# DLRM tower: one table moved from on-chip lookup to gather after the first block, table splitting done in halves, pair units emptied by two engines, finer waits in the MLP layers

A Trainium2 kernel in raw Bass, reviewed for correctness before it was run.

## The reference

~~~python
import numpy as np
import jax
import jax.numpy as jnp
def _softmax(x, axis=-1):
    return jax.nn.softmax(x, axis=axis)
def _gelu(x):
    return jax.nn.gelu(x, approximate=True)
def _silu(x):
    return jax.nn.silu(x)
def _sigmoid(x):
    return jax.nn.sigmoid(x)
def _layernorm(x, axis=-1, eps=1e-05):
    m = jnp.mean(x, axis=axis, keepdims=True)
    v = jnp.var(x, axis=axis, keepdims=True)
    return (x - m) / jnp.sqrt(v + eps)
def _scatter_add(tgt, idx, src, axis=0):
    return tgt.at[idx].add(src)
def _segment_sum(src, seg, n):
    return jax.ops.segment_sum(src, seg, n)
kernel_name = 'mk_dlrm_tower_d1_rec_r8_c86f00'
def setup_inputs(seed: int=0):
    np.random.seed(seed)
    _w = jnp.asarray
    def _rec_inputs():
        import jax
        import jax.numpy as jnp
        _tk = jax.random.key(seed)
        ids = jnp.stack([jax.random.randint(jax.random.fold_in(_tk, 200 + f), (2048,), 0, v, jnp.int32) for f, v in enumerate([1250, 125000, 1000, 1000, 1250, 12500, 1000, 12500, 1000, 1000, 1000, 12500, 1000, 1250, 1000, 1000, 12500, 12500, 12500, 1250, 1250, 12500, 1250, 12500, 1000, 1000])], axis=1)
        tbl_0 = 0.05 * jax.random.normal(jax.random.fold_in(_tk, 500 + 0), (1250, 128), jnp.float32)
        tbl_1 = 0.05 * jax.random.normal(jax.random.fold_in(_tk, 500 + 1), (125000, 128), jnp.float32)
        tbl_2 = 0.05 * jax.random.normal(jax.random.fold_in(_tk, 500 + 2), (1000, 128), jnp.float32)
        tbl_3 = 0.05 * jax.random.normal(jax.random.fold_in(_tk, 500 + 3), (1000, 128), jnp.float32)
        tbl_4 = 0.05 * jax.random.normal(jax.random.fold_in(_tk, 500 + 4), (1250, 128), jnp.float32)
        tbl_5 = 0.05 * jax.random.normal(jax.random.fold_in(_tk, 500 + 5), (12500, 128), jnp.float32)
        tbl_6 = 0.05 * jax.random.normal(jax.random.fold_in(_tk, 500 + 6), (1000, 128), jnp.float32)
        tbl_7 = 0.05 * jax.random.normal(jax.random.fold_in(_tk, 500 + 7), (12500, 128), jnp.float32)
        tbl_8 = 0.05 * jax.random.normal(jax.random.fold_in(_tk, 500 + 8), (1000, 128), jnp.float32)
        tbl_9 = 0.05 * jax.random.normal(jax.random.fold_in(_tk, 500 + 9), (1000, 128), jnp.float32)
        tbl_10 = 0.05 * jax.random.normal(jax.random.fold_in(_tk, 500 + 10), (1000, 128), jnp.float32)
        tbl_11 = 0.05 * jax.random.normal(jax.random.fold_in(_tk, 500 + 11), (12500, 128), jnp.float32)
        tbl_12 = 0.05 * jax.random.normal(jax.random.fold_in(_tk, 500 + 12), (1000, 128), jnp.float32)
        tbl_13 = 0.05 * jax.random.normal(jax.random.fold_in(_tk, 500 + 13), (1250, 128), jnp.float32)
        tbl_14 = 0.05 * jax.random.normal(jax.random.fold_in(_tk, 500 + 14), (1000, 128), jnp.float32)
        tbl_15 = 0.05 * jax.random.normal(jax.random.fold_in(_tk, 500 + 15), (1000, 128), jnp.float32)
        tbl_16 = 0.05 * jax.random.normal(jax.random.fold_in(_tk, 500 + 16), (12500, 128), jnp.float32)
        tbl_17 = 0.05 * jax.random.normal(jax.random.fold_in(_tk, 500 + 17), (12500, 128), jnp.float32)
        tbl_18 = 0.05 * jax.random.normal(jax.random.fold_in(_tk, 500 + 18), (12500, 128), jnp.float32)
        tbl_19 = 0.05 * jax.random.normal(jax.random.fold_in(_tk, 500 + 19), (1250, 128), jnp.float32)
        tbl_20 = 0.05 * jax.random.normal(jax.random.fold_in(_tk, 500 + 20), (1250, 128), jnp.float32)
        tbl_21 = 0.05 * jax.random.normal(jax.random.fold_in(_tk, 500 + 21), (12500, 128), jnp.float32)
        tbl_22 = 0.05 * jax.random.normal(jax.random.fold_in(_tk, 500 + 22), (1250, 128), jnp.float32)
        tbl_23 = 0.05 * jax.random.normal(jax.random.fold_in(_tk, 500 + 23), (12500, 128), jnp.float32)
        tbl_24 = 0.05 * jax.random.normal(jax.random.fold_in(_tk, 500 + 24), (1000, 128), jnp.float32)
        tbl_25 = 0.05 * jax.random.normal(jax.random.fold_in(_tk, 500 + 25), (1000, 128), jnp.float32)
        _rk = jax.random.fold_in(_tk, 7)
        r_dense_features = -0.000292821 + 1.00034 * jax.random.normal(jax.random.fold_in(_rk, 101), (2048, 128), jnp.float32)
        W_top1 = 0.0405887 * jax.random.normal(jax.random.fold_in(_tk, 801), (607, 512), jnp.float32)
        W_top2 = 0.0441942 * jax.random.normal(jax.random.fold_in(_tk, 802), (512, 256), jnp.float32)
        W_top3 = 0.0625 * jax.random.normal(jax.random.fold_in(_tk, 803), (256, 1), jnp.float32)
        b_top1 = jnp.zeros((512,), jnp.float32)
        b_top2 = jnp.zeros((256,), jnp.float32)
        return (r_dense_features, ids, tbl_0, tbl_1, tbl_2, tbl_3, tbl_4, tbl_5, tbl_6, tbl_7, tbl_8, tbl_9, tbl_10, tbl_11, tbl_12, tbl_13, tbl_14, tbl_15, tbl_16, tbl_17, tbl_18, tbl_19, tbl_20, tbl_21, tbl_22, tbl_23, tbl_24, tbl_25, W_top1, b_top1, W_top2, b_top2, W_top3)
    r_dense_features, ids, tbl_0, tbl_1, tbl_2, tbl_3, tbl_4, tbl_5, tbl_6, tbl_7, tbl_8, tbl_9, tbl_10, tbl_11, tbl_12, tbl_13, tbl_14, tbl_15, tbl_16, tbl_17, tbl_18, tbl_19, tbl_20, tbl_21, tbl_22, tbl_23, tbl_24, tbl_25, W_top1, b_top1, W_top2, b_top2, W_top3 = _rec_inputs()
    def _L0_rec_setup():
        import jax, jax.numpy as jnp
        import numpy as np
        F = 26
        _TRIU_I, _TRIU_J = np.triu_indices(F + 1, k=1)
        key = jax.random.key(seed)
        k1, k2 = jax.random.split(key)
        B, D = (4096, 128)
        dense_features = jax.random.normal(k1, (B, D), dtype=jnp.float32)
        sparse_features = jax.random.normal(k2, (B, F, D), dtype=jnp.float32)
        return {'dense_features': dense_features, 'sparse_features': sparse_features}
    _L0_rec_all = _L0_rec_setup()
    _L0_rec_in = {k: v for k, v in _L0_rec_all.items() if k in ()}
    del _L0_rec_all
    return {'r_dense_features': r_dense_features, 'ids': ids, 'tbl_0': tbl_0, 'tbl_1': tbl_1, 'tbl_2': tbl_2, 'tbl_3': tbl_3, 'tbl_4': tbl_4, 'tbl_5': tbl_5, 'tbl_6': tbl_6, 'tbl_7': tbl_7, 'tbl_8': tbl_8, 'tbl_9': tbl_9, 'tbl_10': tbl_10, 'tbl_11': tbl_11, 'tbl_12': tbl_12, 'tbl_13': tbl_13, 'tbl_14': tbl_14, 'tbl_15': tbl_15, 'tbl_16': tbl_16, 'tbl_17': tbl_17, 'tbl_18': tbl_18, 'tbl_19': tbl_19, 'tbl_20': tbl_20, 'tbl_21': tbl_21, 'tbl_22': tbl_22, 'tbl_23': tbl_23, 'tbl_24': tbl_24, 'tbl_25': tbl_25, 'W_top1': W_top1, 'b_top1': b_top1, 'W_top2': W_top2, 'b_top2': b_top2, 'W_top3': W_top3}
def reference(r_dense_features, ids, tbl_0, tbl_1, tbl_2, tbl_3, tbl_4, tbl_5, tbl_6, tbl_7, tbl_8, tbl_9, tbl_10, tbl_11, tbl_12, tbl_13, tbl_14, tbl_15, tbl_16, tbl_17, tbl_18, tbl_19, tbl_20, tbl_21, tbl_22, tbl_23, tbl_24, tbl_25, W_top1, b_top1, W_top2, b_top2, W_top3):
    import jax
    import jax.numpy as jnp
    def _L0_rec_ref(dense_features, sparse_features):
        import jax, jax.numpy as jnp
        import numpy as np
        F = 26
        _TRIU_I, _TRIU_J = np.triu_indices(F + 1, k=1)
        combined = jnp.concatenate([dense_features[:, None, :], sparse_features], axis=1)
        interactions = jnp.einsum('bfd,bgd->bfg', combined, combined)
        interactions_flat = interactions[:, _TRIU_I, _TRIU_J]
        return jnp.concatenate([dense_features, interactions_flat], axis=1)
    e = jnp.stack([tbl_0[ids[:, 0]], tbl_1[ids[:, 1]], tbl_2[ids[:, 2]], tbl_3[ids[:, 3]], tbl_4[ids[:, 4]], tbl_5[ids[:, 5]], tbl_6[ids[:, 6]], tbl_7[ids[:, 7]], tbl_8[ids[:, 8]], tbl_9[ids[:, 9]], tbl_10[ids[:, 10]], tbl_11[ids[:, 11]], tbl_12[ids[:, 12]], tbl_13[ids[:, 13]], tbl_14[ids[:, 14]], tbl_15[ids[:, 15]], tbl_16[ids[:, 16]], tbl_17[ids[:, 17]], tbl_18[ids[:, 18]], tbl_19[ids[:, 19]], tbl_20[ids[:, 20]], tbl_21[ids[:, 21]], tbl_22[ids[:, 22]], tbl_23[ids[:, 23]], tbl_24[ids[:, 24]], tbl_25[ids[:, 25]]], axis=1)
    z = _L0_rec_ref(r_dense_features, e)
    z = z.reshape(z.shape[0], -1)
    h = jnp.concatenate([z, r_dense_features], axis=1)
    h = jnp.maximum(h @ W_top1 + b_top1, 0.0)
    h = jnp.maximum(h @ W_top2 + b_top2, 0.0)
    y = h @ W_top3
    return y
_drawn_inputs = setup_inputs
def setup_inputs(seed=0):
    import zlib
    import numpy as np
    out = dict(_drawn_inputs(seed))
    spreads = {'b_top1': (0.0, 0.1), 'b_top2': (0.0, 0.1)}
    factors = {}
    for name, (base, spread) in spreads.items():
        noise = np.random.default_rng([zlib.crc32(name.encode()), seed]).standard_normal(out[name].shape)
        drawn = base * np.exp(spread * noise) if base else spread * noise
        out[name] = jnp.asarray(drawn.astype(out[name].dtype))
    for name, factor in factors.items():
        out[name] = (out[name] * factor).astype(out[name].dtype)
    return out
~~~

## The kernel before

This version passed the check below.

~~~python
from contextlib import ExitStack
import concourse.bass as bass
from concourse import mybir
F32 = mybir.dt.float32
F16 = mybir.dt.float16
BF16 = mybir.dt.bfloat16
I32 = mybir.dt.int32
ACT = mybir.ActivationFunctionType
ALU = mybir.AluOpType
P = 128
KEPT = (2, 3, 8, 9, 25)
RESIDENT = KEPT + (10, 14, 24)
def dlrm_tower(nc, dense, ids, ids_t, tables, w1, b1, w2, b2, w3, out):
    batch, d_emb = dense.shape
    n_tab = len(tables)
    NF = n_tab + 1
    NP = NF * (NF - 1) // 2
    TILES = batch // P
    TPB = 4
    BLOCKS = TILES // TPB
    COLS = TPB * P
    J = 4
    U = P // J
    GP = 32 * (J - 1) + NF
    H1, H2 = w2.shape
    C1, C2 = H1 // P, H2 // P
    ZC = 3
    ZK = NP // ZC
    assert d_emb == P and ZK * ZC == NP and w1.shape[0] == 2 * P + NP
    TQ = 4
    turned = [f for f in range(NF) if f - 1 not in KEPT]
    FILLS = []
    for f in turned:
        if FILLS and len(FILLS[-1]) < TQ and FILLS[-1][-1] == f - 1:
            FILLS[-1].append(f)
        else:
            FILLS.append([f])
    T_FILLS = len(FILLS)
    FIRST_FILLS = [[f for f in fs if f - 1 not in RESIDENT] for fs in FILLS]
    assert all(fs[-1] - fs[0] == len(fs) - 1 for fs in FIRST_FILLS)
    SLOT = {f: i for i, f in enumerate(turned)}
    GQ = 4
    G_FILLS = U // GQ
    NR, NK = len(RESIDENT), len(KEPT)
    V = tables[RESIDENT[0]].shape[0]
    V_C = -(-V // P)
    V_K = V // V_C
    HALVES = 2
    HC = V_C // HALVES
    assert all(tables[r].shape[0] == V for r in RESIDENT) and V_K * V_C == V and HC * HALVES == V_C
    assert V <= 2048
    A_UNITS = -(-(NF - 1) // TQ)
    UNITS = [("rows", i) for i in range(A_UNITS)] + [("pairs", i) for i in range(ZC)] \
        + [("layer1", i) for i in range(C1)] + [("layer2", i) for i in range(C2)] + [("layer3", 0)]
    NU = len(UNITS)
    ROWS_DONE, PAIRS_DONE, L1_DONE, L2_DONE = A_UNITS, A_UNITS + ZC, A_UNITS + ZC + C1, NU - 1
    W_BANKS = 3
    UNIT_ENGINE = ["V" if k in ("rows", "pairs") else "S" for k, _ in UNITS]
    def emptied_by(engine, n):
        return sum(e == engine for e in UNIT_ENGINE[:n])
    def lookup(o, count):
        plan = [("I", o + 2)] if o + 2 < count else []
        if count == NR:
            plan += [("M", o + 1)] if o + 1 < NR else []
            plan += [("R", o + 2)] if o + 2 < NR else []
        if o + 1 < count:
            plan += [("H", o + 1, h) for h in range(HALVES)]
        return plan + [("O", o)]
    def body_steps():
        plan = []
        for k in range(G_FILLS):
            if k < T_FILLS:
                plan.append(("T", 0, k))
            plan.append(("G", -1, k))
            if k == G_FILLS - 3:
                plan += [("I", 0), ("I", 1)] + [("H", 0, h) for h in range(HALVES)]
        for k in range(max(NK, T_FILLS, A_UNITS)):
            if k < A_UNITS:
                plan.append(("W", k))
            if k < NK:
                plan += lookup(k, NK)
            if k < T_FILLS:
                plan.append(("T", 1, k))
        later = list(range(A_UNITS, NU))
        for t in range(TPB - 1):
            for k in range(G_FILLS):
                if t + 2 < TPB and k < T_FILLS:
                    plan.append(("T", t + 2, k))
                plan.append(("G", t, k))
                if k % 2 == 1 and later:
                    plan.append(("W", later.pop(0)))
        assert not later
        return plan + [("D",)]
    def first_steps():
        plan = [("I", 0), ("I", 1), ("R", 0), ("M", 0), ("R", 1)] + [("H", 0, h) for h in range(HALVES)]
        for k in range(NR):
            plan += lookup(k, NR)
            if k >= NR - T_FILLS:
                plan.append(("T", 0, k - (NR - T_FILLS)))
        for t in range(TPB - 1):
            for k in range(G_FILLS):
                if k < T_FILLS:
                    plan.append(("T", t + 1, k))
                plan.append(("G", t, k))
        return plan + [("D",)]
    FIRST, BODY = first_steps(), body_steps()
    LAST = [("G", -1, k) for k in range(G_FILLS)] + [("W", n) for n in range(NU)]
    with ExitStack() as ctx:
        def sb(name, shape, dt=F32):
            return ctx.enter_context(nc.sbuf_tensor(name, shape, dt))
        def bank(name):
            return ctx.enter_context(nc.psum_tensor(name, [P, 512], F32))
        def sem(name):
            return ctx.enter_context(nc.semaphore(name))
        idx = sb("idx", [P, TPB, n_tab], I32)
        rows = sb("rows", [P, TPB, len(turned), P])
        emb_t = sb("emb_t", [P, TPB, P, 32])
        dense_t = sb("dense_t", [P, COLS])
        gram = sb("gram", [P, TPB * U, NF])
        h1_pairs = sb("h1_pairs", [P, C1 * COLS])
        pair_rows = h1_pairs[:, 0:J * NP].rearrange("p (j z) -> p j z", j=J)
        h1 = h1_pairs[:].rearrange("p (c n) -> p c n", c=C1)
        h2_pairs = sb("h2_pairs", [P, ZC * COLS])
        pair_cols = h2_pairs[0:ZK, :].rearrange("p (c n) -> p c n", c=ZC)
        h2 = h2_pairs[:, 0:C2 * COLS].rearrange("p (c n) -> p c n", c=C2)
        w1z = sb("w1z", [ZK, ZC, H1])
        w1d = sb("w1d", [P, H1])
        w2s = sb("w2s", [P, C1, H2])
        w3s = sb("w3s", [P, C2])
        b1s = sb("b1s", [P, C1])
        b2s = sb("b2s", [P, C2])
        y = sb("y", [1, COLS])
        ident = sb("ident", [P, P])
        parts_sb = sb("parts", [V_K, NR - 2, 3 * V_C * P], BF16)
        parts = [parts_sb[:, r, :] for r in range(NR - 2)] \
            + [x[0:V_K, 0:3 * V_C * P // 2].bitcast(BF16) for x in (h1_pairs, h2_pairs)]
        parts = [x.rearrange("p (i c d) -> p i c d", i=3, c=V_C) for x in parts]
        onehot = sb("onehot", [V_K, HALVES, HC, COLS], BF16)
        ids_row = sb("ids_row", [P, 2, COLS], I32)
        ids_f16 = sb("ids_f16", [P, 2, COLS], F16)
        row_i32 = sb("row_i32", [V_K, V_C], I32)
        row_f32 = sb("row_f32", [V_K, V_C])
        scratch = gram[:].rearrange("p s b -> p (s b)")
        table_in = [scratch[0:V_K, i * V_C * P:(i + 1) * V_C * P] for i in range(2)]
        rest = scratch[0:V_K, 2 * V_C * P:3 * V_C * P]
        w1_second = h1_pairs[:, C1 * COLS - H1:]
        assert 3 * V_C * P // 2 <= min(ZC * COLS, C1 * COLS - H1)
        assert TPB * U * NF >= 3 * V_C * P
        t_bank = [bank(f"t_bank{i}") for i in range(2)]
        g_bank = [bank(f"g_bank{i}") for i in range(2)]
        w_bank = [bank(f"w_bank{i}") for i in range(W_BANKS)]
        o_bank = bank("o_bank")
        idx_loaded = [sem(f"idx_loaded{t}") for t in range(TPB)]
        dense_loaded = [sem(f"dense_loaded{t}") for t in range(TPB)]
        gathered = [[sem(f"gathered{t}_{k}") for k in range(T_FILLS)] for t in range(TPB)]
        rows_free = sem("rows_free")
        weights_loaded = sem("weights_loaded")
        table_loaded = [sem(f"table_loaded{i}") for i in range(2)]
        high_made = sem("high_made")
        rest_made = sem("rest_made")
        mid_made = sem("mid_made")
        low_made = sem("low_made")
        ids_loaded = [sem(f"ids_loaded{i}") for i in range(2)]
        ids_turned = sem("ids_turned")
        numbers_made = sem("numbers_made")
        row_ready = sem("row_ready")
        onehot_made = sem("onehot_made")
        onehot_used = sem("onehot_used")
        looked_up = sem("looked_up")
        lookup_by_s = sem("lookup_by_s")
        ident_zeroed = sem("ident_zeroed")
        ident_ready = sem("ident_ready")
        pad_zeroed = sem("pad_zeroed")
        w1d_ready = sem("w1d_ready")
        transposed = sem("transposed")
        emb_by_v = sem("emb_by_v")
        emb_by_s = sem("emb_by_s")
        dense_t_ready = sem("dense_t_ready")
        multiplied = sem("multiplied")
        gram_by_v = sem("gram_by_v")
        gram_by_s = sem("gram_by_s")
        unit_filled = sem("unit_filled")
        unit_by_v = sem("unit_by_v")
        unit_by_s = sem("unit_by_s")
        stored = sem("stored")
        NT = TPB * T_FILLS
        NG = TPB * G_FILLS
        assert T_FILLS % 2 == 0 and NG % 2 == 0
        N_WEIGHTS = 7
        dense_tiles = dense.rearrange("(p n) d -> p n d", n=TILES)
        ids_tiles = ids.rearrange("(p n) f -> p n f", n=TILES)
        out_tiles = out.rearrange("(p n) one -> p (n one)", n=TILES)
        def gathers(b, k):
            return (len([f for f in FIRST_FILLS[k] if f > 0])) + len([f for f in FILLS[k] if f > 0]) * b
        def lookups(b, o, first):
            return o if first else NR - NK + NK * b + o
        def slot_loads(b, o, first):
            if first:
                return o // 2 + 1
            per_block = len(range(o % 2, NK, 2))
            return len(range(o % 2, NR, 2)) - per_block + per_block * b + o // 2 + 1
        def blocks(eng, body):
            body(0, FIRST)
            with eng.Fori(1, BLOCKS) as b:
                body(b, BODY)
            body(BLOCKS, LAST)
        block = ctx.enter_context(nc.Block())
        @block.sync
        def _(sp):
            def load_idx(b, t):
                sp.dma_start(idx[:, t, :], ids_tiles[:, bass.ds(b * TPB + t, 1), :].rearrange("p n f -> p (n f)")
                             ).then_inc(idx_loaded[t], 16)
            def load_dense(b, t):
                sp.dma_start(rows[:, t, 0, :], dense_tiles[:, bass.ds(b * TPB + t, 1), :].rearrange("p n d -> p (n d)")
                             ).then_inc(dense_loaded[t], 16)
            def load_tile(b, t):
                sp.wait_ge(transposed, NT * (b - 1) + T_FILLS * (t + 1))
                load_idx(b, t)
                load_dense(b, t)
            def load_ids(b, o, first=False):
                if not first or o >= 2:
                    sp.wait_ge(ids_turned, lookups(b, max(o - 1, 0), first))
                row = ids_t[RESIDENT[o]:RESIDENT[o] + 1, bass.ds(COLS * b, COLS)]
                sp.dma_start(ids_row[:, o % 2, :], row.partition_broadcast(P).rearrange("p o n -> p (o n)")
                             ).then_inc(ids_loaded[o % 2], 16)
            def load_table(r):
                if r >= 2:
                    sp.wait_ge(low_made, r - 1)
                sp.dma_start(table_in[r % 2], tables[RESIDENT[r]].rearrange("(q c) d -> q (c d)", c=V_C)
                             ).then_inc(table_loaded[r % 2], 16)
            load_idx(0, 0)
            for r in range(2):
                load_table(r)
                load_ids(0, r, True)
            for t in range(1, TPB):
                load_idx(0, t)
            for r in range(2, NR):
                load_table(r)
                load_ids(0, r, True)
                if r - 2 < TPB:
                    load_dense(0, r - 2)
            for dst, src in (
                (w1z[:], w1[P:P + NP, :].rearrange("(c p) n -> p c n", p=ZK)),
                (w1d[:], w1[0:P, :]), (w1_second, w1[P + NP:, :]),
                (w2s[:], w2.rearrange("(p c) n -> p c n", c=C1)),
                (w3s[:], w3.rearrange("(p c) one -> p (c one)", c=C2)),
                (b1s[:], b1.rearrange("(p c) -> p c", c=C1)),
                (b2s[:], b2.rearrange("(p c) -> p c", c=C2)),
            ):
                sp.dma_start(dst, src).then_inc(weights_loaded, 16)
            with sp.Fori(1, BLOCKS) as b:
                load_tile(b, 0)
                load_ids(b, 0)
                load_ids(b, 1)
                for t in range(1, TPB):
                    load_tile(b, t)
                for o in range(2, NK):
                    load_ids(b, o)
            sp.wait_ge(stored, 16 * BLOCKS)
        @block.gpsimd
        def _(pool):
            def gather_block(b, again, ts=range(TPB)):
                for t in ts:
                    pool.wait_ge(idx_loaded[t], 16 * (b + 1))
                    for k in range(T_FILLS):
                        if again:
                            pool.wait_ge(transposed, NT * (b - 1) + T_FILLS * t + k + 1)
                            pool.sem_inc(rows_free, 1)
                        for f in FILLS[k] if again else FIRST_FILLS[k]:
                            if f > 0:
                                nc.gpsimd.indirect_dma_start(
                                    rows[:, t, SLOT[f], :], None, tables[f - 1],
                                    bass.IndirectOffsetOnAxis(ap=idx[:, t, f - 1:f], axis=0),
                                ).then_inc(gathered[t][k], 16)
            nc.gpsimd.iota(row_i32[:], pattern=[[1, V_C]], base=0, channel_multiplier=V_C).then_inc(numbers_made, 1)
            nc.gpsimd.memset(ident[:], 0.0).then_inc(ident_zeroed, 1)
            pool.wait_ge(ident_zeroed, 1)
            nc.gpsimd.affine_select(out=ident[:], in_=ident[:], compare_op=ALU.not_equal, fill=1.0,
                                    base=0, pattern=[[-1, P]], channel_multiplier=1).then_inc(ident_ready, 1)
            gather_block(0, False)
            with pool.Fori(1, BLOCKS) as b:
                gather_block(b, True)
        @block.tensor
        def _(pe):
            def transposes(b, t, k, first):
                n = T_FILLS * t + k
                if k == 0:
                    pe.wait_ge(dense_loaded[t], 16 * (b + 1))
                pe.wait_ge(gathered[t][k], 16 * gathers(b, k))
                if n >= 2 or not first:
                    pe.wait_ge(emb_by_s if n % 2 else emb_by_v, NT // 2 * b + n // 2)
                for i, f in enumerate(FIRST_FILLS[k] if first else FILLS[k]):
                    last = nc.tensor.transpose(t_bank[n % 2][:, i * P:(i + 1) * P], rows[:, t, SLOT[f], :], ident[:])
                last.then_inc(transposed, 1)
            def products(b, t, k, first):
                m = G_FILLS * t + k
                if k == 0:
                    n = T_FILLS * (t + 1)
                    pe.wait_ge(emb_by_v, NT // 2 * b + n // 2)
                    pe.wait_ge(emb_by_s, NT // 2 * b + n // 2)
                    if t == 0:
                        pe.wait_ge(lookup_by_s, lookups(b, NR if first else NK, first))
                if not (first and m < 2):
                    pe.wait_ge(gram_by_v, NG * b + m - 1)
                    pe.wait_ge(gram_by_s, NG * b + m - 1)
                for i in range(GQ):
                    group = emb_t[:, t % TPB, J * (GQ * k + i):J * (GQ * k + i + 1), :]
                    last = nc.tensor.matmul(g_bank[m % 2][0:GP, i * J * NF:(i + 1) * J * NF],
                                            group.rearrange("p j f -> p (j f)")[:, 0:GP], group[:, :, 0:NF],
                                            start=True, stop=True)
                last.then_inc(multiplied, 1)
            def select(b, o, first):
                if first:
                    pe.wait_ge(low_made, o + 1)
                if not first or o > 0:
                    pe.wait_ge(lookup_by_s, lookups(b, o, first))
                for h in range(HALVES):
                    pe.wait_ge(onehot_made, HALVES * lookups(b, o, first) + h + 1)
                    for c in range(HC):
                        for part in range(3):
                            last = nc.tensor.matmul(o_bank[:], parts[o][:, part, HC * h + c, :], onehot[:, h, c, :],
                                                    start=(h == c == part == 0),
                                                    stop=(h == HALVES - 1 and c == HC - 1 and part == 2))
                    if h < HALVES - 1:
                        last.then_inc(onehot_used, 1)
                last.then_inc(looked_up, 1)
            def unit(b, n):
                kind, i = UNITS[n]
                to = w_bank[n % W_BANKS]
                done = b - 1
                if n == 0:
                    pe.wait_ge(unit_by_s, emptied_by("S", NU) * done + 1)
                if n >= W_BANKS:
                    last_fill = n - W_BANKS
                    if UNIT_ENGINE[last_fill] == "V":
                        pe.wait_ge(unit_by_v, emptied_by("V", NU) * done + emptied_by("V", last_fill + 1))
                    else:
                        pe.wait_ge(unit_by_s, emptied_by("S", NU) * done + emptied_by("S", last_fill + 1) + 1)
                if kind == "rows":
                    if i == 0:
                        pe.wait_ge(gram_by_v, NG * b)
                        pe.wait_ge(gram_by_s, NG * b)
                    for q, a in enumerate(range(TQ * i, min(TQ * i + TQ, NF - 1))):
                        last = nc.tensor.transpose(to[:, q * P:q * P + GP], gram[0:GP, :, a], ident[0:GP, 0:GP])
                elif kind == "pairs":
                    if i == 0:
                        pe.wait_ge(unit_by_v, emptied_by("V", NU) * done + emptied_by("V", ROWS_DONE))
                    for j in range(J):
                        last = nc.tensor.transpose(to[0:ZK, j * P:(j + 1) * P],
                                                   pair_rows[:, j, i * ZK:(i + 1) * ZK], ident[:])
                elif kind == "layer1":
                    if i == 0:
                        pe.wait_ge(unit_by_v, emptied_by("V", NU) * done + emptied_by("V", PAIRS_DONE))
                        pe.wait_ge(dense_t_ready, b)
                    cols = slice(i, H1, C1)
                    nc.tensor.matmul(to[:], w1d[:, cols], dense_t[:], start=True, stop=False)
                    for c in range(ZC):
                        last = nc.tensor.matmul(to[:], w1z[:, c, cols], pair_cols[:, c, :],
                                                start=False, stop=(c == ZC - 1))
                elif kind == "layer2":
                    if i == 0:
                        pe.wait_ge(unit_by_s, emptied_by("S", NU) * done + emptied_by("S", L1_DONE) + 1)
                    for c in range(C1):
                        last = nc.tensor.matmul(to[:], w2s[:, c, i:H2:C2], h1[:, c, :],
                                                start=(c == 0), stop=(c == C1 - 1))
                else:
                    pe.wait_ge(unit_by_s, emptied_by("S", NU) * done + emptied_by("S", L2_DONE) + 1)
                    for c in range(C2):
                        last = nc.tensor.matmul(to[0:1, :], w3s[:, c:c + 1], h2[:, c, :],
                                                start=(c == 0), stop=(c == C2 - 1))
                last.then_inc(unit_filled, 1)
            def body(b, plan):
                first = plan is FIRST
                for kind, *at in plan:
                    if kind == "T":
                        transposes(b, *at, first)
                    elif kind == "G":
                        if first and at == [0, 0]:
                            pe.wait_ge(pad_zeroed, 1)
                        products(b, *at, first)
                    elif kind == "O":
                        select(b, *at, first)
                    elif kind == "W":
                        unit(b, *at)
                if first:
                    pe.wait_ge(weights_loaded, 16 * N_WEIGHTS)
                    pe.wait_ge(w1d_ready, 1)
            pe.wait_ge(ident_ready, 1)
            blocks(pe, body)
        def empty_tile_bank(eng, b, t, k, first):
            n = T_FILLS * t + k
            fs = FIRST_FILLS[k] if first else FILLS[k]
            eng.wait_ge(transposed, NT * b + n + 1)
            src = t_bank[n % 2][:, 0:len(fs) * P].rearrange("p (f s) -> p s f", f=len(fs))
            return emb_t[:, t, :, fs[0]:fs[-1] + 1], src
        def gram_part(m, t, k, j):
            q = slice(32 * j, min(32 * j + 32, GP))
            src = g_bank[m % 2][:, 0:GQ * J * NF].rearrange("p (g j b) -> p g j b", g=GQ, j=J)
            s = U * (t % TPB) + GQ * k
            return gram[q, s:s + GQ, :], src[q, :, j, :]
        def unit_bank(eng, b, n):
            eng.wait_ge(unit_filled, NU * (b - 1) + n + 1)
            return w_bank[n % W_BANKS]
        @block.vector
        def _(dve):
            def flat(r, i):
                return parts[r][:, i].rearrange("p c d -> p (c d)")
            def cut_rest(r):
                dve.wait_ge(high_made, r + 1)
                if r > 0:
                    dve.wait_ge(low_made, r)
                nc.vector.tensor_tensor(rest, table_in[r % 2], flat(r, 0), ALU.subtract).then_inc(rest_made, 1)
            def cut_low(r):
                dve.wait_ge(mid_made, r + 1)
                nc.vector.tensor_tensor(flat(r, 2), rest, flat(r, 1), ALU.subtract).then_inc(low_made, 1)
            def one_hot(b, o, h, first):
                if h == 0:
                    dve.wait_ge(ids_turned, lookups(b, o, first) + 1)
                if not first or o > 0:
                    if h < HALVES - 1:
                        dve.wait_ge(onehot_used, lookups(b, o, first))
                    else:
                        dve.wait_ge(looked_up, lookups(b, o, first))
                for c in range(HC):
                    at = HC * h + c
                    last = nc.vector.tensor_scalar(onehot[:, h, c, :], ids_f16[0:V_K, o % 2, :],
                                                   row_f32[:, at:at + 1], None, ALU.is_equal)
                last.then_inc(onehot_made, 1)
            dve.wait_ge(numbers_made, 1)
            nc.vector.tensor_copy(row_f32[:], row_i32[:]).then_inc(row_ready, 1)
            nc.vector.memset(emb_t[:, :, :, NF:], 0.0).then_inc(pad_zeroed, 1)
            dve.wait_ge(row_ready, 1)
            def body(b, plan):
                first = plan is FIRST
                for kind, *at in plan:
                    if kind == "T":
                        t, k = at
                        if (T_FILLS * t + k) % 2 == 0:
                            if not first and t == k == 0:
                                dve.wait_ge(dense_t_ready, b)
                            dst, src = empty_tile_bank(dve, b, t, k, first)
                            nc.vector.tensor_copy(dst, src).then_inc(emb_by_v, 1)
                    elif kind == "G":
                        t, k = at
                        m = G_FILLS * t + k
                        dve.wait_ge(multiplied, NG * b + m + 1)
                        for j in (0, 1):
                            last = nc.vector.tensor_copy(*gram_part(m, t, k, j))
                        last.then_inc(gram_by_v, 1)
                    elif kind == "R":
                        cut_rest(*at)
                    elif kind == "M":
                        cut_low(*at)
                    elif kind == "H":
                        one_hot(b, *at, first)
                    elif kind == "W" and UNIT_ENGINE[at[0]] == "V":
                        work, i = UNITS[at[0]]
                        src = unit_bank(dve, b, at[0])
                        if work == "rows":
                            for q, a in enumerate(range(TQ * i, min(TQ * i + TQ, NF - 1))):
                                first_pair = a * NF - a * (a + 1) // 2
                                block_a = src[:, q * P:(q + 1) * P].rearrange("p (j b) -> p j b", j=J)
                                last = nc.vector.tensor_copy(pair_rows[:, :, first_pair:first_pair + NF - 1 - a],
                                                             block_a[:, :, a + 1:NF])
                        else:
                            last = nc.vector.tensor_copy(pair_cols[:, i, :], src[0:ZK, :])
                        last.then_inc(unit_by_v, 1)
                if first:
                    dve.wait_ge(weights_loaded, 16 * N_WEIGHTS)
                    nc.vector.tensor_tensor(w1d[:], w1d[:], w1_second, ALU.add).then_inc(w1d_ready, 1)
                    dve.wait_ge(w1d_ready, 1)
            blocks(dve, body)
        @block.scalar
        def _(act):
            def cut_high(r):
                act.wait_ge(table_loaded[r % 2], 16 * (r // 2 + 1))
                nc.scalar.copy(parts[r][:, 0].rearrange("p c d -> p (c d)"), table_in[r % 2]).then_inc(high_made, 1)
            def cut_middle(r):
                act.wait_ge(rest_made, r + 1)
                nc.scalar.copy(parts[r][:, 1].rearrange("p c d -> p (c d)"), rest).then_inc(mid_made, 1)
            def body(b, plan):
                first = plan is FIRST
                for kind, *at in plan:
                    if kind == "T":
                        t, k = at
                        if (T_FILLS * t + k) % 2 == 1:
                            dst, src = empty_tile_bank(act, b, t, k, first)
                            nc.scalar.copy(dst, src).then_inc(emb_by_s, 1)
                    elif kind == "G":
                        t, k = at
                        m = G_FILLS * t + k
                        act.wait_ge(multiplied, NG * b + m + 1)
                        for j in (2, 3):
                            last = nc.scalar.copy(*gram_part(m, t, k, j))
                        last.then_inc(gram_by_s, 1)
                    elif kind == "I":
                        o, = at
                        act.wait_ge(ids_loaded[o % 2], 16 * slot_loads(b, o, first))
                        if not first or o >= 2:
                            act.wait_ge(onehot_made, HALVES * lookups(b, max(o - 1, 0), first))
                        nc.scalar.copy(ids_f16[:, o % 2, :], ids_row[:, o % 2, :]).then_inc(ids_turned, 1)
                    elif kind == "R":
                        cut_high(*at)
                    elif kind == "M":
                        cut_middle(*at)
                    elif kind == "O":
                        o, = at
                        act.wait_ge(looked_up, lookups(b, o, first) + 1)
                        nc.scalar.copy(emb_t[:, :, :, RESIDENT[o] + 1],
                                       o_bank[:].rearrange("p (t s) -> p t s", t=TPB)).then_inc(lookup_by_s, 1)
                    elif kind == "D":
                        if not first:
                            act.wait_ge(stored, 16 * b)
                            act.wait_ge(unit_filled, NU * (b - 1) + L1_DONE)
                        act.wait_ge(emb_by_v, NT // 2 * b + T_FILLS // 2 * (TPB - 1) + 1)
                        for t in range(TPB):
                            last = nc.scalar.copy(
                                dense_t[:].rearrange("p (j t u) -> p t j u", j=J, t=TPB)[:, t],
                                emb_t[:, t, :, 0].rearrange("p (u j) -> p j u", j=J))
                        last.then_inc(dense_t_ready, 1)
                    elif kind == "W" and UNIT_ENGINE[at[0]] == "S":
                        work, i = UNITS[at[0]]
                        src = unit_bank(act, b, at[0])
                        if work == "layer1":
                            last = nc.scalar.activation(h1[:, i, :], src[:], ACT.Relu, bias=b1s[:, i:i + 1])
                        elif work == "layer2":
                            last = nc.scalar.activation(h2[:, i, :], src[:], ACT.Relu, bias=b2s[:, i:i + 1])
                        else:
                            last = nc.scalar.copy(y[:].rearrange("o (u j t) -> o j t u", j=J, t=TPB),
                                                  src[0:1, :].rearrange("o (j t u) -> o j t u", j=J, t=TPB))
                        last.then_inc(unit_by_s, 1)
                        if work == "layer3":
                            act.wait_ge(unit_by_s, emptied_by("S", NU) * b + 1)
                            act.dma_start(out_tiles[:, bass.ds(TPB * (b - 1), TPB)],
                                          y[:].rearrange("o (q t) -> o q t", t=TPB)).then_inc(stored, 16)
                if first:
                    act.wait_ge(weights_loaded, 16 * N_WEIGHTS)
                    nc.scalar.copy(y[:, 0:1], b1s[0:1, 0:1]).then_inc(unit_by_s, 1)
            blocks(act, body)
N_TABLES = 26
_INS = ["r_dense_features", "ids"] + [f"tbl_{i}" for i in range(N_TABLES)] + ["W_top1", "b_top1", "W_top2", "b_top2", "W_top3"]
def kernel(**inputs):
    import numpy as _np
    import concourse.bacc as _bacc
    from concourse import mybir as _mybir
    from concourse.bass_utils import run_bass_kernel_spmd as _run
    nc = _bacc.Bacc("TRN2", target_bir_lowering=False, num_devices=1)
    arrays, aps = {}, {}
    for name in _INS:
        a = _np.ascontiguousarray(inputs[name])
        arrays[f"in_{name}"] = a
        aps[name] = nc.dram_tensor(f"in_{name}", a.shape, _mybir.dt.from_np(a.dtype), kind="ExternalInput").ap()
    batch, n_tab = arrays["in_ids"].shape
    a = _np.ascontiguousarray(arrays["in_ids"].reshape(P, batch // P, n_tab).transpose(2, 1, 0).reshape(n_tab, batch))
    arrays["in_ids_t"] = a
    ids_t = nc.dram_tensor("in_ids_t", a.shape, _mybir.dt.from_np(a.dtype), kind="ExternalInput").ap()
    out = nc.dram_tensor("out_y", (batch, 1), F32, kind="ExternalOutput").ap()
    dlrm_tower(nc, aps["r_dense_features"], aps["ids"], ids_t, [aps[f"tbl_{i}"] for i in range(N_TABLES)],
               aps["W_top1"], aps["b_top1"], aps["W_top2"], aps["b_top2"], aps["W_top3"], out)
    r = _run(nc, [arrays], core_ids=[0])
    return r.results[0]["out_y"]
~~~

## The change

The change shortens the start-up and balances the engines. Table 25 stays resident only for the first block and is gathered afterwards. The three-way bf16 split of each resident table runs in halves, so ScalarE, VectorE and the lookup matmuls can overlap, and the first two tables are loaded from the ScalarE queue. Row and pair units alternate between VectorE and ScalarE, and the MLP layers have finer waits.

~~~diff
--- before.py
+++ after.py
@@ -7,10 +7,10 @@
 I32 = mybir.dt.int32
 ACT = mybir.ActivationFunctionType
 ALU = mybir.AluOpType
 P = 128
-KEPT = (2, 3, 8, 9, 25)
-RESIDENT = KEPT + (10, 14, 24)
+KEPT = (2, 3, 8, 9)
+RESIDENT = KEPT + (10, 14, 24, 25)
 def dlrm_tower(nc, dense, ids, ids_t, tables, w1, b1, w2, b2, w3, out):
     batch, d_emb = dense.shape
     n_tab = len(tables)
     NF = n_tab + 1
@@ -54,16 +54,16 @@
         + [("layer1", i) for i in range(C1)] + [("layer2", i) for i in range(C2)] + [("layer3", 0)]
     NU = len(UNITS)
     ROWS_DONE, PAIRS_DONE, L1_DONE, L2_DONE = A_UNITS, A_UNITS + ZC, A_UNITS + ZC + C1, NU - 1
     W_BANKS = 3
-    UNIT_ENGINE = ["V" if k in ("rows", "pairs") else "S" for k, _ in UNITS]
+    UNIT_ENGINE = ["VS"[i % 2] if k in ("rows", "pairs") else "S" for k, i in UNITS]
     def emptied_by(engine, n):
         return sum(e == engine for e in UNIT_ENGINE[:n])
     def lookup(o, count):
         plan = [("I", o + 2)] if o + 2 < count else []
         if count == NR:
-            plan += [("M", o + 1)] if o + 1 < NR else []
-            plan += [("R", o + 2)] if o + 2 < NR else []
+            plan += [("M", o + 1, h) for h in range(HALVES) if o + 1 < NR]
+            plan += [("R", o + 2, h) for h in range(HALVES) if o + 2 < NR]
         if o + 1 < count:
             plan += [("H", o + 1, h) for h in range(HALVES)]
         return plan + [("O", o)]
     def body_steps():
@@ -74,12 +74,12 @@
             plan.append(("G", -1, k))
             if k == G_FILLS - 3:
                 plan += [("I", 0), ("I", 1)] + [("H", 0, h) for h in range(HALVES)]
         for k in range(max(NK, T_FILLS, A_UNITS)):
+            if k < NK:
+                plan += lookup(k, NK)
             if k < A_UNITS:
                 plan.append(("W", k))
-            if k < NK:
-                plan += lookup(k, NK)
             if k < T_FILLS:
                 plan.append(("T", 1, k))
         later = list(range(A_UNITS, NU))
         for t in range(TPB - 1):
@@ -91,9 +91,10 @@
                     plan.append(("W", later.pop(0)))
         assert not later
         return plan + [("D",)]
     def first_steps():
-        plan = [("I", 0), ("I", 1), ("R", 0), ("M", 0), ("R", 1)] + [("H", 0, h) for h in range(HALVES)]
+        plan = [("R", 0, h) for h in range(HALVES)] + [("I", 0)] + [("M", 0, h) for h in range(HALVES)]
+        plan += [("H", 0, h) for h in range(HALVES)] + [("I", 1)] + [("R", 1, h) for h in range(HALVES)]
         for k in range(NR):
             plan += lookup(k, NR)
             if k >= NR - T_FILLS:
                 plan.append(("T", 0, k - (NR - T_FILLS)))
@@ -203,8 +204,15 @@
             body(0, FIRST)
             with eng.Fori(1, BLOCKS) as b:
                 body(b, BODY)
             body(BLOCKS, LAST)
+        def load_table(eng, r):
+            eng.dma_start(table_in[r % 2], tables[RESIDENT[r]].rearrange("(q c) d -> q (c d)", c=V_C)
+                          ).then_inc(table_loaded[r % 2], 16)
+        def half(x, h):
+            return x[:, h * HC * P:(h + 1) * HC * P]
+        def part(r, i, h):
+            return half(parts[r][:, i].rearrange("p c d -> p (c d)"), h)
         block = ctx.enter_context(nc.Block())
         @block.sync
         def _(sp):
             def load_idx(b, t):
@@ -222,21 +230,16 @@
                     sp.wait_ge(ids_turned, lookups(b, max(o - 1, 0), first))
                 row = ids_t[RESIDENT[o]:RESIDENT[o] + 1, bass.ds(COLS * b, COLS)]
                 sp.dma_start(ids_row[:, o % 2, :], row.partition_broadcast(P).rearrange("p o n -> p (o n)")
                              ).then_inc(ids_loaded[o % 2], 16)
-            def load_table(r):
-                if r >= 2:
-                    sp.wait_ge(low_made, r - 1)
-                sp.dma_start(table_in[r % 2], tables[RESIDENT[r]].rearrange("(q c) d -> q (c d)", c=V_C)
-                             ).then_inc(table_loaded[r % 2], 16)
             load_idx(0, 0)
             for r in range(2):
-                load_table(r)
                 load_ids(0, r, True)
             for t in range(1, TPB):
                 load_idx(0, t)
             for r in range(2, NR):
-                load_table(r)
+                sp.wait_ge(low_made, HALVES * (r - 1))
+                load_table(sp, r)
                 load_ids(0, r, True)
                 if r - 2 < TPB:
                     load_dense(0, r - 2)
             for dst, src in (
@@ -309,13 +312,13 @@
                                             group.rearrange("p j f -> p (j f)")[:, 0:GP], group[:, :, 0:NF],
                                             start=True, stop=True)
                 last.then_inc(multiplied, 1)
             def select(b, o, first):
-                if first:
-                    pe.wait_ge(low_made, o + 1)
                 if not first or o > 0:
                     pe.wait_ge(lookup_by_s, lookups(b, o, first))
                 for h in range(HALVES):
+                    if first:
+                        pe.wait_ge(low_made, HALVES * o + h + 1)
                     pe.wait_ge(onehot_made, HALVES * lookups(b, o, first) + h + 1)
                     for c in range(HC):
                         for part in range(3):
                             last = nc.tensor.matmul(o_bank[:], parts[o][:, part, HC * h + c, :], onehot[:, h, c, :],
@@ -344,29 +347,32 @@
                         last = nc.tensor.transpose(to[:, q * P:q * P + GP], gram[0:GP, :, a], ident[0:GP, 0:GP])
                 elif kind == "pairs":
                     if i == 0:
                         pe.wait_ge(unit_by_v, emptied_by("V", NU) * done + emptied_by("V", ROWS_DONE))
+                        pe.wait_ge(unit_by_s, emptied_by("S", NU) * done + emptied_by("S", ROWS_DONE) + 1)
                     for j in range(J):
                         last = nc.tensor.transpose(to[0:ZK, j * P:(j + 1) * P],
                                                    pair_rows[:, j, i * ZK:(i + 1) * ZK], ident[:])
                 elif kind == "layer1":
                     if i == 0:
-                        pe.wait_ge(unit_by_v, emptied_by("V", NU) * done + emptied_by("V", PAIRS_DONE))
                         pe.wait_ge(dense_t_ready, b)
                     cols = slice(i, H1, C1)
                     nc.tensor.matmul(to[:], w1d[:, cols], dense_t[:], start=True, stop=False)
+                    if i == 0:
+                        pe.wait_ge(unit_by_v, emptied_by("V", NU) * done + emptied_by("V", PAIRS_DONE))
+                        pe.wait_ge(unit_by_s, emptied_by("S", NU) * done + emptied_by("S", PAIRS_DONE) + 1)
                     for c in range(ZC):
                         last = nc.tensor.matmul(to[:], w1z[:, c, cols], pair_cols[:, c, :],
                                                 start=False, stop=(c == ZC - 1))
                 elif kind == "layer2":
-                    if i == 0:
-                        pe.wait_ge(unit_by_s, emptied_by("S", NU) * done + emptied_by("S", L1_DONE) + 1)
                     for c in range(C1):
+                        if i == 0 and c in (0, C1 - 1):
+                            pe.wait_ge(unit_by_s, emptied_by("S", NU) * done + emptied_by("S", L1_DONE) + (c > 0))
                         last = nc.tensor.matmul(to[:], w2s[:, c, i:H2:C2], h1[:, c, :],
                                                 start=(c == 0), stop=(c == C1 - 1))
                 else:
-                    pe.wait_ge(unit_by_s, emptied_by("S", NU) * done + emptied_by("S", L2_DONE) + 1)
                     for c in range(C2):
+                        pe.wait_ge(unit_by_s, emptied_by("S", NU) * done + emptied_by("S", L2_DONE) - C2 + c + 2)
                         last = nc.tensor.matmul(to[0:1, :], w3s[:, c:c + 1], h2[:, c, :],
                                                 start=(c == 0), stop=(c == C2 - 1))
                 last.then_inc(unit_filled, 1)
             def body(b, plan):
@@ -400,20 +406,29 @@
             return gram[q, s:s + GQ, :], src[q, :, j, :]
         def unit_bank(eng, b, n):
             eng.wait_ge(unit_filled, NU * (b - 1) + n + 1)
             return w_bank[n % W_BANKS]
+        def empty_unit(copy, n, src):
+            work, i = UNITS[n]
+            if work == "pairs":
+                return copy(pair_cols[:, i, :], src[0:ZK, :])
+            for q, a in enumerate(range(TQ * i, min(TQ * i + TQ, NF - 1))):
+                first_pair = a * NF - a * (a + 1) // 2
+                block_a = src[:, q * P:(q + 1) * P].rearrange("p (j b) -> p j b", j=J)
+                last = copy(pair_rows[:, :, first_pair:first_pair + NF - 1 - a], block_a[:, :, a + 1:NF])
+            return last
         @block.vector
         def _(dve):
-            def flat(r, i):
-                return parts[r][:, i].rearrange("p c d -> p (c d)")
-            def cut_rest(r):
-                dve.wait_ge(high_made, r + 1)
+            def cut_rest(r, h):
+                dve.wait_ge(high_made, HALVES * r + h + 1)
                 if r > 0:
-                    dve.wait_ge(low_made, r)
-                nc.vector.tensor_tensor(rest, table_in[r % 2], flat(r, 0), ALU.subtract).then_inc(rest_made, 1)
-            def cut_low(r):
-                dve.wait_ge(mid_made, r + 1)
-                nc.vector.tensor_tensor(flat(r, 2), rest, flat(r, 1), ALU.subtract).then_inc(low_made, 1)
+                    dve.wait_ge(low_made, HALVES * (r - 1) + h + 1)
+                nc.vector.tensor_tensor(half(rest, h), half(table_in[r % 2], h), part(r, 0, h), ALU.subtract
+                                        ).then_inc(rest_made, 1)
+            def cut_low(r, h):
+                dve.wait_ge(mid_made, HALVES * r + h + 1)
+                nc.vector.tensor_tensor(part(r, 2, h), half(rest, h), part(r, 1, h), ALU.subtract
+                                        ).then_inc(low_made, 1)
             def one_hot(b, o, h, first):
                 if h == 0:
                     dve.wait_ge(ids_turned, lookups(b, o, first) + 1)
                 if not first or o > 0:
@@ -453,32 +468,25 @@
                         cut_low(*at)
                     elif kind == "H":
                         one_hot(b, *at, first)
                     elif kind == "W" and UNIT_ENGINE[at[0]] == "V":
-                        work, i = UNITS[at[0]]
-                        src = unit_bank(dve, b, at[0])
-                        if work == "rows":
-                            for q, a in enumerate(range(TQ * i, min(TQ * i + TQ, NF - 1))):
-                                first_pair = a * NF - a * (a + 1) // 2
-                                block_a = src[:, q * P:(q + 1) * P].rearrange("p (j b) -> p j b", j=J)
-                                last = nc.vector.tensor_copy(pair_rows[:, :, first_pair:first_pair + NF - 1 - a],
-                                                             block_a[:, :, a + 1:NF])
-                        else:
-                            last = nc.vector.tensor_copy(pair_cols[:, i, :], src[0:ZK, :])
-                        last.then_inc(unit_by_v, 1)
+                        empty_unit(nc.vector.tensor_copy, at[0], unit_bank(dve, b, at[0])).then_inc(unit_by_v, 1)
                 if first:
                     dve.wait_ge(weights_loaded, 16 * N_WEIGHTS)
                     nc.vector.tensor_tensor(w1d[:], w1d[:], w1_second, ALU.add).then_inc(w1d_ready, 1)
                     dve.wait_ge(w1d_ready, 1)
             blocks(dve, body)
         @block.scalar
         def _(act):
-            def cut_high(r):
-                act.wait_ge(table_loaded[r % 2], 16 * (r // 2 + 1))
-                nc.scalar.copy(parts[r][:, 0].rearrange("p c d -> p (c d)"), table_in[r % 2]).then_inc(high_made, 1)
-            def cut_middle(r):
-                act.wait_ge(rest_made, r + 1)
-                nc.scalar.copy(parts[r][:, 1].rearrange("p c d -> p (c d)"), rest).then_inc(mid_made, 1)
+            def cut_high(r, h):
+                if h == 0:
+                    act.wait_ge(table_loaded[r % 2], 16 * (r // 2 + 1))
+                nc.scalar.copy(part(r, 0, h), half(table_in[r % 2], h)).then_inc(high_made, 1)
+            def cut_middle(r, h):
+                act.wait_ge(rest_made, HALVES * r + h + 1)
+                nc.scalar.copy(part(r, 1, h), half(rest, h)).then_inc(mid_made, 1)
+            for r in range(2):
+                load_table(act, r)
             def body(b, plan):
                 first = plan is FIRST
                 for kind, *at in plan:
                     if kind == "T":
@@ -524,8 +532,10 @@
                         if work == "layer1":
                             last = nc.scalar.activation(h1[:, i, :], src[:], ACT.Relu, bias=b1s[:, i:i + 1])
                         elif work == "layer2":
                             last = nc.scalar.activation(h2[:, i, :], src[:], ACT.Relu, bias=b2s[:, i:i + 1])
+                        elif work != "layer3":
+                            last = empty_unit(nc.scalar.copy, at[0], src)
                         else:
                             last = nc.scalar.copy(y[:].rearrange("o (u j t) -> o j t u", j=J, t=TPB),
                                                   src[0:1, :].rearrange("o (j t u) -> o j t u", j=J, t=TPB))
                         last.then_inc(unit_by_s, 1)
~~~

## The check

The check is the build for the chip, then a run in the instruction-level simulator with its race detector on. The run must end, and the outputs must be finite and agree with the reference within bounds. The ways it can end:

A. it passes
B. a data race: two accesses to the same memory (SBUF, PSUM or DRAM) that nothing orders, a PSUM bank conflict among them
C. a semaphore race: a wait that different increments can meet, or an increment or clear that is not ordered with a wait and can change what the wait sees
D. deadlock or hang: instructions wait on each other for ever, whether the build finds the cycle, the simulator stops, or the run times out
E. NaN or inf turns up in an output or on the way
F. wrong values: finite, but they differ from the reference by more than the check allows
G. a read of memory that was never written or still holds another tile's data, or an access out of bounds
H. the build refuses the kernel: no space, an operand or instruction that the hardware rules do not allow, or a check of the builder such as low-precision accumulation
I. the chip stops the program with an error

## The review, before the run

**Shapes and space.** `KEPT` has 4 entries and `RESIDENT` 8, all with V = 1000, so V_C = 8, V_K = 125 and HC = 4. `turned` has 23 features. `FILLS` is [0-2], [5-8], [11-14], [15-18], [19-22], [23-26], so T_FILLS stays 6. `FIRST_FILLS` ends in [23,24] and every group stays consecutive, so the asserts hold. `rows` grows by 2 KiB. The buffers sum to about 209,400 B per partition, against roughly 212,990 usable by the Trainium skill's SBUF page.

**Table 25 after block 0.** `gathers(b, 5)` = 2 + 4b matches two gathers in the first block and four per later block. Slot 22 is never transposed in block 0. Column 26 of `emb_t` comes from lookup 7 first, and `products` waits for `lookup_by_s` ≥ 8. Later it comes from the ordinary transpose path.

**Lookup counts with NK = 4.** `lookups(1,0)` = 8. `slot_loads(1,0)` = 4−2+2+0+1 = 5. Each later block uses each `ids_row` slot twice, and the waits on `ids_turned` and `onehot_made` cover the previous user of the slot.

**Split in halves.** Each of `high_made`, `rest_made`, `mid_made` and `low_made` is raised by one engine in (r, h) order, so the value 2r+h+1 names exactly one half.
- `rest` half h is rewritten only after `low_made` ≥ 2(r−1)+h+1. That covers VectorE's own read and, through `mid_made`, ScalarE's read.
- SP reloads `table_in[r % 2]` after `HALVES * (r - 1)`, when both halves of table r−2 are finished.
- `table_loaded[i]` now takes a ScalarE-queue DMA and then SP DMAs. The SP load is ordered behind ScalarE's wait for the first, through `high_made` and `low_made`.
- `select` waits 2o+h+1 before it reads chunks 4h to 4h+3. Its loop variable `part` shadows the helper only inside `select`.

**Units.** There are 17 units: 6 emptied by V and 11 by S. `unit_by_s` starts at 1.
- Unit 0 waits for 11·done+1. The last users of all three banks (14, 15, 16) are S units, so no V wait is missing there. Later units wait for unit n−3 on the engine that empties it.
- `pairs` waits V ≥ 6·done+4 and S ≥ 11·done+4, which is all seven row units.
- `layer1` issues the dense matmul early, after `dense_t_ready` and after its bank was freed (V ≥ 5). It then waits V ≥ 6 and S ≥ 5 before reading `pair_cols`.
- `layer2` waits 8 for chunks 0-2 (1+3+1+3) and 9 for chunk 3.
- `layer3` waits 10 and then 11, the first and second `h2` chunk.
- The store waits 11b+1.

**Aliases.** `pair_rows`/`h1` and `pair_cols`/`h2` share memory. ScalarE's new writes to the pair views are waited for by PE before it reads them, and the later overwrites wait on `unit_filled`. Across blocks, unit 0's wait orders layer 2 and layer 3 before the next pair writes. Tables 6 and 7, split into these same buffers, are consumed by PE before the first unit. `w1_second` is read before `w1d_ready`, which PE waits for.

**Gram scratch.** The first gram copies follow `multiplied`, which follows all eight lookups, so `table_in` and `rest` are dead by then.

**Deadlock.** Every engine walks the same plan. The only forward dependence is H(o+1) on O(o), as before, and PE's O(o) needs only earlier items. In the first plan, R(r) and I(r) sit in lookup r−2. SP's load for them needs M(r−2), which sits in lookup r−3. In the body, moving W after the lookup adds no wait on a later step.

**Numerics.** The halves compute the same subtractions, and ScalarE copies of fp32 data were already in use.

**Least trust.** The partial counts on `unit_by_s` in layers 2 and 3 are the weakest place, since an error of one would read a stale chunk. They come out exact. A small doubt is `+ (c > 0)`, which adds a bool to a loop expression when the kernel is built.

Chances: A 89%, B 3%, C 2%, D 2%, E 0.5%, F 1%, G 0.5%, H 1.5%, I 0.5%.

Forecast: A

## The result

The version passed the check.

## Which parts matter

Each of these was run through the same check:

- the change without its part at lines 226 to 314 (from `def load_table(r):`) of the kernel before: failed with a data race ("RaceCondition: Single-core race (core 0) / WRITE(gram) without proper synchronization with prior op WRITE(gram) that updates table_loaded0 to 16, but this WRITE only waited on table_loaded0 >= 0. Both are SDMA packets (numbered per (queue, engine) ring, over the whole run, in the order their producers registered them): prior is packets on HWDGE queue of Activation (qActDynamicHW) engines 0,1,2,3,4 (#0 on engine 0); current is packets on HWDGE queue of SP (qSPDynamicHW) engines 0,1,2,3,4 (#1 on engine 0): different DMA queues, and nothing but a waited sem")
- the change without its part at lines 357 to 369 (from `for c in range(ZC):`) of the kernel before: failed with a data race ("RaceCondition: Single-core race (core 0) / READ(h2_pairs) without proper synchronization with prior op WRITE(h2_pairs) which is DVE instruction #244, but this READ is only synchronized with DVE instructions through #243. / Prior Instruction I-2654 : DVE TensorCopy wait:S[unit_filled]>=R[DVE_tmp_2651] out=[dt.float32@h2_pairs_set+1024:[[1536, 117], [1, 512]]] in=[dt.float32@w_bank0_set:[[512, 117], [1, 512]]]  update:S[unit_by_v]++1")

## Why

The full version passed. Two runs with a part left out show that two of its edits are needed. The rest rests on counting.

**First table loads.** The loads of tables 0 and 1 move to ScalarE's queue: `for r in range(2):` / `load_table(act, r)`. SP must then stop issuing them and must wait for whole tables afterwards: `sp.wait_ge(low_made, HALVES * (r - 1))`.

Without the part at lines 226 to 314, SP keeps its own loads 0 and 1. Both queues then write the same staging area, which lies in `gram`. The run failed with a race between an Activation-queue write and an SP-queue write that "only waited on table_loaded0 >= 0".

In the full version SP's load of table 2 waits for `low_made` ≥ 2. That needs both `cut_low` halves of table 0, which follow `mid_made`, `rest_made`, `high_made` and the wait on `table_loaded[0]`. SP's write therefore comes after ScalarE's DMA and after all its readers. The old count `r - 1` would have let it go after half 0 only (not run alone).

**Layer 1 and the pair columns.** The V wait was taken from the head of layer 1, and two waits were put after the dense matmul:
`pe.wait_ge(unit_by_v, emptied_by("V", NU) * done + emptied_by("V", PAIRS_DONE))` and its `unit_by_s` twin.

Without the part at lines 357 to 369 the run failed on `h2_pairs`. The unordered write goes to offset 1024 = 2·512, which is pair column 2, filled by unit 9. Layer 1's first unit is number 10. Its bank wait covers unit 7, V ≥ 5, while unit 9 is the sixth V unit.

The message says the read was synchronised "through #243", one instruction short. This fits the loop plan. `products(0, 7)` waits for `gram_by_v` up to fill 5, and on VectorE the second copy of fill 5 comes just before unit 9. In the full version V ≥ 6·done+6 and S ≥ 11·done+5 cover all three pair units.

**Finer waits in layers 2 and 3.** `unit_by_s` starts at 1 and is raised by ScalarE in order. Per block it counts 3 row units, 1 pair unit, 4 in layer 1, 2 in layer 2 and 1 in layer 3.
- Layer 2 waits for 8, then 9 before chunk 3.
- Layer 3 waits for 10, then 11.

One less in any of them would leave the write of a chunk unordered with its read, at least in `LAST`, where no `products` call stands between the layers (not run). The second partial run does not test this. Its first error is in layer 1, and leaving the part out restores the old coarse waits of layers 2 and 3.

**Rows shared by two engines.** VectorE and ScalarE now fill disjoint columns of `pair_rows`. The first pair unit waits for V ≥ 6·done+4 and S ≥ 11·done+4, which covers all seven row units. Without the S wait, row unit 5 would be covered by no bank wait up to the first pair unit, unit 7, only by that of unit 8; units 4 and 6 already wait for units 1 and 3 (not run).

**Halves of the split.** Each split semaphore has a single raiser in (r, h) order, so 2r+h+1 names one half. `select` waits for `HALVES * o + h + 1` before chunks 4h to 4h+3. The staging half `rest` is reused only after `low_made` ≥ 2(r−1)+h+1.

**Table 25.** `gathers(b, 5)` = 2 + 4b matches the lists. Slot 22 is not read in the first block, where `emb_t` column 26 comes from the lookup.

The evidence does not settle which of these waits is exactly minimal, nor whether the change saves time.

## On a chip

No chip run and no timing is shown, so neither the behaviour under real timing nor the hoped-for gain is settled. The race message lists engines 0 to 4 for the table loads, which fits the Trainium skill's page "DMA: Bandwidth & Descriptors": 125 partitions divide over only five engines, so these loads may be slow whether SP or ScalarE issues them.

## The review in hindsight

The forecast was right. Two steps decided it, and both match the places where the partial runs broke. One is the statement that the SP load "is ordered behind ScalarE's wait for the first, through `high_made` and `low_made`". The other is that layer 1 "then waits V ≥ 6 and S ≥ 5 before reading `pair_cols`", set apart from the bank's V ≥ 5. The second run failed exactly in the gap between 5 and 6.

The place it trusted least, the partial counts of layers 2 and 3, was counted correctly, though no run tests it by itself.

One small inaccuracy: "Every engine walks the same plan" holds for the PE, VectorE and ScalarE only. SP and GpSimd follow their own order. The review did treat SP's loads separately, but it did not trace GpSimd's wait on `transposed`. That wait line is unchanged and the run ended.

## What to carry to other kernels

When a load moves to another engine's queue, remove it from the old queue and trace the chain from the first DMA to the next write of that buffer; the run that left SP's own loads in place raced at once. When a wait is moved past an early matmul, compare the operand's count with the bank's count: a bank wait one short of the last producer does not protect the operand. When a step is cut in halves, rescale every wait on the semaphores that each half now raises.
